# A change to a kernel

A Trainium2 kernel in Tile for eight cores. Each change is traced through the code before it is run; then its result is given, and at the end why.

## The inputs

From the reference program:

~~~python
kernel_name = 'mk_adj_resnorm_d2_adj_r2_5b0937'
~~~

The reference program's inputs, by name, type and shape, before any split over the cores:

~~~text
x: bfloat16 [16, 512, 128]
adj: bfloat16 [512, 512]
L0_gnn_W1: bfloat16 [256, 128]
L0_gnn_b1: bfloat16 [256]
L0_gnn_g1: bfloat16 [256]
L0_gnn_be1: bfloat16 [256]
L0_gnn_W2: bfloat16 [128, 256]
L0_gnn_b2: bfloat16 [128]
L0_gnn_g2: bfloat16 [128]
L0_gnn_be2: bfloat16 [128]
L1_gnn_alpha_train: bfloat16 [512]
L1_gnn_w: bfloat16 [128, 128]
L1_gnn_d: bfloat16 [128]
L1_gnn_fc_in_w: bfloat16 [128, 128]
L1_gnn_fc_in_b: bfloat16 [128]
~~~

## The kernel

This version passes the check below.

~~~python
import concourse.bass as bass
import concourse.tile as tile
from concourse import mybir
from concourse.kernels.custom_comms.operand import DstId, get_peer_info, remote_transfer
from concourse.libnrt import ArmIdentity
from math import comb
BF = mybir.dt.bfloat16
F32 = mybir.dt.float32
ALU = mybir.AluOpType
ACT = mybir.ActivationFunctionType
AX = mybir.AxisListType
EPS = 1e-5
DT = 0.125
SH = 0.125
GROUPS = [list(range(8))]
BY_LOGICAL = {ArmIdentity(k, n=128).logical: ArmIdentity(k, n=128).pa for k in range(128)}
def input_shard_spec():
    return {"x": (("core_a", "core_b", "hbm"), None, None)}
def kernel(tc, ins, outs):
    nc = tc.nc
    out = outs[0]
    V, S, P, T = nc.vector, nc.scalar, nc.gpsimd, nc.tensor
    with tc.sbuf_pool(name="c", bufs=1) as sb, tc.psum_pool(name="pm", bufs=8) as pm:
        def st(shape, dt, name):
            return sb.tile(shape, dt, name=name)
        def bank(nm, dt=F32):
            return pm.tile([128, 512 if dt == F32 else 1024], dt, name=nm, tag="bank")
        wn = st([128, 128], BF, "wn")
        vec = st([8, 128], BF, "vec")
        al = st([128, 4], BF, "al")
        A = st([128, 4, 512], BF, "A")
        X = st([128, 2, 512], BF, "X")
        w1n = st([128, 2, 128], BF, "w1n")
        w2n = st([128, 256], BF, "w2n")
        fcw = st([128, 128], BF, "fcw")
        ident = st([128, 128], BF, "ident")
        ident2 = st([128, 128], BF, "ident2")
        dI = st([128, 128], BF, "dI")
        ones = st([128, 128], BF, "ones")
        mones = st([128, 1], BF, "mones")
        Cb = st([128, 128], BF, "Cb")
        ex1 = st([128, 2, 3], F32, "ex1")
        ex2 = st([128, 3], F32, "ex2")
        ev1 = st([128, 8, 6], F32, "ev1")
        ev2 = st([128, 8, 3], F32, "ev2")
        GX2 = st([128, 8, 4, 64], BF, "GX2")
        GX3 = st([128, 8, 4, 64], BF, "GX3")
        G3 = st([128, 4, 512], BF, "G3")
        GM = st([128, 8, 9, 16], BF, "GM")
        every = [st([128, 8, 512], BF, f"every{b}") for b in range(2)]
        pid = nc.tensor.partition_id()
        pidp = nc.gpsimd.partition_id()
        PQ = st([128, 272], BF, "PQ")
        coefs = sorted({comb(k, j) for k in range(8) for j in range(k + 1)})
        sid = {c: st([128, 128], BF, f"sid{c}") for c in coefs + [9]}
        fcs = {c: st([128, 128], BF, f"fcs{c}") for c in sorted({comb(8, j) for j in range(9)})}
        with tc.collective(replica_groups=GROUPS, shared_outs=[ev1[:], ev2[:], GX2[:], GX3[:], GM[:], every[0][:], every[1][:]], sems=11) as cc, \
                tc.manual_schedule():
            S.preload_act_table_set("abs_reciprocal_sqrt_and_small")
            adj = ins["adj"].rearrange("(p k) m -> p k m", k=4)
            nc.sync.dma_start(A[:, 0:2, :], adj[:, 0:2, :])
            nc.scalar.dma_start(A[:, 2:4, :], adj[:, 2:4, :])
            nc.sync.dma_start(al[:], ins["L1_gnn_alpha_train"].rearrange("(p k) -> p k", k=4))
            nc.sync.dma_start(X[:], ins["x"].rearrange("b (p k) d -> p b (k d)", k=4))
            nc.sync.dma_start(w1n[:], ins["L0_gnn_W1"].rearrange("(c p) d -> p c d", c=2))
            nc.sync.dma_start(wn[:], ins["L1_gnn_w"][:, :])
            nc.sync.dma_start(vec[4:5, :], ins["L1_gnn_d"][:].unsqueeze(0))
            nc.sync.dma_start(vec[0:2, :], ins["L0_gnn_g1"].rearrange("(c p) -> c p", c=2))
            nc.sync.dma_start(vec[2:4, :], ins["L0_gnn_be1"].rearrange("(c p) -> c p", c=2))
            nc.sync.dma_start(vec[5:6, :], ins["L1_gnn_fc_in_b"][:].unsqueeze(0))
            nc.sync.dma_start(vec[6:7, :], ins["L0_gnn_g2"][:].unsqueeze(0))
            nc.sync.dma_start(vec[7:8, :], ins["L0_gnn_be2"][:].unsqueeze(0))
            V.memset(ones[:], 1.0)
            V.memset(mones[:], -1.0)
            mask = st([128, 128, 6], BF, "mask")
            V.memset(mask[:], 1.0)
            V.memset(ex1[:], 1.0)
            V.memset(ex2[:], 1.0)
            eps = st([128, 1], F32, "eps")
            V.memset(eps[:], EPS)
            re = st([128, 4], F32, "re")
            V.memset(re[:], 0.36787944117144233)
            P.affine_select(out=ident[:], in_=ones[:], compare_op=ALU.is_equal, fill=0.0, base=0,
                            pattern=[[-1, 128]], channel_multiplier=1)
            nc.gpsimd.dma_start(fcw[:], ins["L1_gnn_fc_in_w"][:, :])
            nc.gpsimd.dma_start(w2n[:], ins["L0_gnn_W2"][:, :])
            pid16 = pidp * 16
            wide = ones[:].unsqueeze(1).to_broadcast([128, 4, 128])
            def warm(n, nm, half=False):
                wb = bank(nm)
                for _ in range(n):
                    T.matmul(wb[:], lhsT=ones[:], rhs=wide, start=True, stop=True)
                if half:
                    T.matmul(wb[:, 0:256], lhsT=ones[:], rhs=wide[:, 0:2, :], start=True, stop=True)
            warm(5, "w0", True)
            A4 = A[:].rearrange("p k (q j) -> p k j q", j=4)
            rs = st([128, 4], F32, "rs")
            junkA = st([128, 512], BF, "junkA")
            Ad = st([128, 4, 128], BF, "Ad")
            dps = bank("dps")
            ats = [bank(f"at{j}", BF) for j in range(4)]
            V.tensor_scalar(Cb[:], ident[:], 1.0 / 128, None, ALU.subtract)
            V.tensor_scalar(mask[:, :, 3], ident[:], -1.0, 1.0, ALU.mult, ALU.add)
            V.tensor_scalar(dI[:], ident[:], -1.0, None, ALU.mult)
            V.tensor_scalar(ident2[:], ident[:], 2.0, None, ALU.mult)
            sl = list(sid)
            for c in sl[:10]:
                V.tensor_scalar(sid[c][:], Cb[:], DT * c, None, ALU.mult)
            junkV = st([128, 512], BF, "junkV")
            for k in (0, 2):
                P.affine_select(out=Ad[:, k, :], in_=A4[:, k, k, :], compare_op=ALU.is_equal, fill=0.0, base=0,
                                pattern=[[-1, 128]], channel_multiplier=1)
                S.activation(junkA[:], A[:, k, :], ACT.Copy, accum_out=rs[:, k:k + 1])
                V.tensor_tensor_reduce(junkV[:].rearrange("p (q j) -> p q j", j=4), A[:, k + 1, :].rearrange("p (q j) -> p q j", j=4),
                                       mask[:, :, 2 - k:6 - k], 1.0, 0.0, ALU.mult, ALU.add, rs[:, k + 1:k + 2])
            first = [True]
            def colsum(k):
                for j in range(4):
                    T.matmul(dps[:, j:j + 1], lhsT=A4[:, k, j, :], rhs=ones[:, 0:1], start=first[0], stop=False,
                             skip_group_check=True)
                    first[0] = False
            def tposeA(j, k):
                T.transpose(ats[j][:, k * 128:(k + 1) * 128], A4[:, k, j, :], ident[:])
            for k in range(2):
                colsum(k)
            for j, k in ((0, 0), (0, 1), (1, 0), (1, 1), (2, 0)):
                tposeA(j, k)
            for k in range(2, 4):
                colsum(k)
            tposeA(0, 2)
            for j in range(4):
                if j % 2 == 0:
                    T.matmul(dps[:, j:j + 1], lhsT=Ad[:, j, :], rhs=mones[:], start=False, stop=True, skip_group_check=True)
            for j in range(4):
                for k in range((3, 2, 1, 0)[j], 4):
                    tposeA(j, k)
            deg = st([128, 4], F32, "deg")
            dinv = st([128, 4], F32, "dinv")
            V.scalar_tensor_tensor(deg[:], dps[:, 0:4], 1.0, rs[:, 0:4], ALU.add, ALU.add)
            ab = st([128, 4], F32, "ab")
            S.activation(dinv[:], deg[:], ACT.Abs_reciprocal_sqrt)
            AT = st([128, 4, 512], BF, "AT")
            Xs = st([128, 2, 4, 128], BF, "Xs")
            Xv = X[:].rearrange("p b (k d) -> p b k d", k=4)
            dR = st([128, 4, 128], BF, "dR")
            def xs(E, b, k):
                E.tensor_scalar(Xs[:, b, k, :], Xv[:, b, k, :], dinv[:, k:k + 1], None, ALU.mult)
            def unself(k):
                P.tensor_tensor(A4[:, k, k, :], A4[:, k, k, :], ident[:], ALU.subtract)
            P.tensor_tensor(ab[:], re[:], al[:], ALU.pow)
            for k in range(2):
                S.activation(dR[:, k, :], ident[:], ACT.Copy, scale=dinv[:, k:k + 1])
            for j in range(2):
                V.tensor_copy(AT[:, j, :], ats[j][:, 0:512])
                xs(V, 0, j)
            for k in range(2, 4):
                V.tensor_scalar(dR[:, k, :], ident[:], dinv[:, k:k + 1], None, ALU.mult)
            xs(V, 0, 2)
            xs(P, 0, 3)
            V.tensor_copy(AT[:, 2, :], ats[2][:, 0:512])
            S.copy(AT[:, 3, :], ats[3][:, 0:512])
            for k in range(2):
                xs(P, 1, k)
            xs(V, 1, 2)
            V.tensor_scalar(ab[:], ab[:], 1.0, 2.0 / DT, ALU.add, ALU.mult)
            xs(V, 1, 3)
            V.reciprocal(ab[:], ab[:])
            G = st([128, 4, 512], BF, "G")
            G4 = G[:].rearrange("p k (q j) -> p k j q", j=4)
            for k in (0, 2, 1, 3):
                unself(k)
            drow = st([128, 512], F32, "drow")
            aggT = st([128, 2, 512], BF, "aggT")
            wT = st([128, 128], BF, "wT")
            w1T = st([128, 256], BF, "w1T")
            tp = bank("tp", BF)
            T.transpose(tp[:, 256:384], w1n[:, 0, :], ident[:])
            T.transpose(tp[:, 384:512], w1n[:, 1, :], ident[:])
            agg = [bank("agg0")]
            def agg_id(b, js=range(4)):
                for j in js:
                    T.matmul(agg[b][:, j * 128:(j + 1) * 128], lhsT=Xs[:, b, j, :], rhs=ident[:],
                             start=(j == 0), stop=False, skip_group_check=True)
            def agg_mm(b, j, stop=None):
                T.matmul(agg[b][:], lhsT=Xs[:, b, j, :], rhs=AT[:, j, :], start=False, stop=(j == 3) if stop is None else stop, skip_group_check=True)
            drp = bank("drp")
            for j in range(2):
                agg_id(0, (j,))
                agg_mm(0, j)
            T.matmul(drp[:], lhsT=ones[:], rhs=dR[:].rearrange("p k q -> p (k q)"), start=True, stop=True)
            T.transpose(tp[:, 0:128], wn[:], ident[:])
            agg_id(0, range(2, 4))
            agg_mm(0, 3, False)
            agg_mm(0, 2, True)
            S.copy(drow[:], drp[:])
            S.copy(w1T[:], tp[:, 256:512])
            for k in range(2):
                S.activation(G[:, k, :], A[:, k, :], ACT.Copy, scale=ab[:, k:k + 1])
            asum = st([128, 2], F32, "asum")
            ahl = st([128, 2], BF, "ahl")
            def scale_agg(b):
                V.tensor_tensor_reduce(aggT[:, b, :], agg[b][:], drow[:], 1.0, 0.0, ALU.mult, ALU.add, asum[:, b:b + 1])
            fm = st([128, 1], F32, "fm")
            fb = st([128, 1], F32, "fb")
            scale_agg(0)
            V.tensor_scalar(G[:, 2, :], A[:, 2, :], ab[:, 2:3], None, ALU.mult)
            agg.append(bank("agg1"))
            agg_id(1)
            for j in range(4):
                agg_mm(1, j)
            h1 = {}
            bs = st([128, 2, 2, 6], F32, "bs")
            def do_w1(b):
                for c in range(2):
                    h1[c, b] = bank(f"h1{c}{b}")
                    T.matmul(h1[c, b][:], lhsT=w1T[:, c * 128:(c + 1) * 128], rhs=aggT[:, b, :], start=True, stop=True)
            do_w1(0)
            tv = bank("tv", BF)
            T.transpose(tv[:, 0:8], vec[:], ident[0:8, 0:8])
            T.transpose(tv[:, 512:640], w2n[:, 0:128], ident[:])
            T.transpose(tv[:, 640:768], w2n[:, 128:256], ident[:])
            scale_agg(1)
            vc = st([128, 8], F32, "vc")
            ssq = st([128, 2], F32, "ssq")
            junk1 = st([128, 512], BF, "junk1")
            m2 = st([128, 1], F32, "m2")
            S.activation(junk1[:], h1[0, 0][:], ACT.Square, scale=1.0 / 32, accum_out=ssq[:, 0:1])
            S.copy(vc[:], tv[:, 0:8])
            S.copy(wT[:], tp[:, 0:128])
            dc = st([128, 1], F32, "dc")
            wTd = st([128, 128], BF, "wTd")
            do_w1(1)
            V.bn_stats(bs[:, 1, 0, :], h1[1, 0][:])
            P.tensor_copy(PQ[:, 0:16], Cb[:, bass.ds(pid16, 16)])
            P.tensor_tensor(asum[:, 0:1], asum[:, 0:1], asum[:, 1:2], ALU.add)
            P.tensor_copy(ahl[:, 0:1], asum[:, 0:1])
            P.tensor_tensor(ahl[:, 1:2], asum[:, 0:1], ahl[:, 0:1], ALU.subtract)
            P.tensor_scalar(dc[:], vc[:, 4:5], 0.0, 1.0, ALU.max, ALU.min)
            P.tensor_scalar(wTd[:], wT[:], dc[:], None, ALU.mult)
            smp = bank("smp")
            T.matmul(smp[:, 0:1], lhsT=w1T[:, 0:128], rhs=ahl[:, 0:1], start=True, stop=False)
            T.matmul(smp[:, 0:1], lhsT=w1T[:, 0:128], rhs=ahl[:, 1:2], start=False, stop=True)
            S.activation(junk1[:], h1[0, 1][:], ACT.Square, scale=1.0 / 32, accum_out=ssq[:, 1:2])
            S.activation(ex1[:, 0, 1:2], smp[:, 0:1], ACT.Copy, scale=1.0 / 1024)
            S.activation(m2[:], smp[:, 0:1], ACT.Square, scale=1.0 / 1024)
            xtp = bank("xtp", BF)
            for b in range(2):
                for k in range(4):
                    T.transpose(xtp[:, b * 512 + k * 128:b * 512 + (k + 1) * 128], Xv[:, b, k, :], ident[:])
            V.tensor_reduce(fm[:], fcw[:], AX.X, ALU.add)
            V.bn_stats(bs[:, 1, 1, :], h1[1, 1][:])
            V.scalar_tensor_tensor(ex1[:, 0, 2:3], ssq[:, 0:1], ssq[:, 1:2], m2[:], ALU.add, ALU.subtract)
            V.bn_aggr(ex1[:, 1, 1:3], bs[:, 1].rearrange("p b s -> p (b s)"))
            inc1 = cc.remote_dma_broadcast_einops(ev1[:], ex1[:].rearrange("p c s -> p (c s)"),
                                                  remote_sem=cc.sems[0], repeat="R p f -> S p R f")
            cc.wait_inc(cc.sems[0], inc1, acquire=[ev1[:]])
            wp = bank("wp")
            T.matmul(wp[:, 0:128], lhsT=wT[:], rhs=wTd[:], start=True, stop=False)
            T.matmul(wp[:, 0:128], lhsT=ident[:], rhs=dI[:], start=False, stop=True)
            D = st([128, 128], BF, "D")
            V.tensor_scalar(G[:, 3, :], A[:, 3, :], ab[:, 3:4], None, ALU.mult)
            hs = st([128, 2, 2, 512], BF, "hs")
            for c in range(2):
                S.activation(hs[:, c, c, :], h1[c, c][:], ACT.Copy, scale=vc[:, c:c + 1])
            V.tensor_scalar(hs[:, 1, 0, :], h1[1, 0][:], vc[:, 1:2], None, ALU.mult)
            S.activation(D[:], wp[:, 0:128], ACT.Copy, scale=DT)
            xT = st([128, 2, 512], BF, "xT")
            def evac_xT(b):
                S.activation(xT[:, b, :], xtp[:, b * 512:(b + 1) * 512], ACT.Identity, bias=vc[:, 7:8])
            evac_xT(0)
            GT = st([128, 4, 512], BF, "GT")
            gs = st([128, 2, 4, 64], BF, "gs")
            gts = [bank(f"gt{h}", BF) for h in range(2)]
            def tposeG(h):
                for jj in range(2):
                    for k in range(4):
                        o = jj * 512 + k * 128
                        T.transpose(gts[h][:, o:o + 128], G4[:, k, h * 2 + jj, :], ident[:])
            def evac_GT(h):
                S.copy(GT[:, 2 * h:2 * h + 2, :].rearrange("p j n -> p (j n)"), gts[h][:])
            tposeG(0)
            tposeG(1)
            warm(1, "w3")
            D2 = st([128, 128], BF, "D2")
            D4 = PQ[:, 64:192]
            def Pk(k):
                o = 16 * k if k < 4 else 128 + 16 * k
                return PQ[:, o:o + 16]
            P.tensor_scalar(fb[:], vc[:, 5:6], 1.0 / SH, None, ALU.mult)
            P.tensor_tensor(fm[:], fb[:], fm[:], ALU.subtract)
            P.tensor_scalar(fm[:], fm[:], 1.0 / 128, None, ALU.mult)
            for c in fcs:
                P.tensor_scalar(fcs[c][:], fcw[:], fm[:], float(c), ALU.add, ALU.mult)
            for c in sl[10:]:
                P.tensor_scalar(sid[c][:], Cb[:], DT * c, None, ALU.mult)
            def gpow(i):
                gp = bank(f"gp{i}")
                for j in range(4):
                    for k in range(4):
                        rhs = GT[:, k, bass.ds(pid * 64, 64)] if i == 0 else gs[:, 0, k, :]
                        T.matmul(gp[:, j * 64:(j + 1) * 64], lhsT=G4[:, k, j, :], rhs=rhs, start=(k == 0), stop=(k == 3))
                return gp
            p1 = wp
            T.matmul(p1[:, 144:160], lhsT=ident[:], rhs=Pk(0), start=True, stop=False, skip_group_check=True)
            T.matmul(p1[:, 144:160], lhsT=D[:], rhs=Pk(0), start=False, stop=True, skip_group_check=True)
            T.matmul(p1[:, 160:288], lhsT=ident2[:], rhs=D[:], start=False, stop=False, skip_group_check=True)
            T.matmul(p1[:, 160:288], lhsT=D[:], rhs=D[:], start=False, stop=True, skip_group_check=True)
            warm(2, "w4")
            mv1 = st([128, 2, 2], F32, "mv1")
            bv1 = st([128, 2], F32, "bv1")
            rs1 = st([128, 2], F32, "rs1")
            mg1 = st([128, 2], F32, "mg1")
            u1 = st([128, 2], F32, "u1")
            for c in range(2):
                V.bn_aggr(mv1[:, c, :], ev1[:, :, 3 * c:3 * c + 3])
            S.activation(rs1[:], mv1[:, :, 1], ACT.Abs_reciprocal_sqrt, bias=eps[:])
            V.tensor_tensor(mg1[:], mv1[:, :, 0], vc[:, 0:2], ALU.mult)
            V.scalar_tensor_tensor(bv1[:], mv1[:, :, 1], EPS, vc[:, 2:4], ALU.add, ALU.mult)
            for c in range(2):
                V.scalar_tensor_tensor(u1[:, c:c + 1], bv1[:, c:c + 1], rs1[:, c:c + 1], mg1[:, c:c + 1], ALU.mult, ALU.subtract)
            hT = st([128, 2, 2, 512], BF, "hT")
            w2s = st([128, 256], BF, "w2s")
            o2 = {}
            bs2 = st([128, 2, 6], F32, "bs2")
            def relu(c, b):
                if (c, b) == (0, 1):
                    S.activation(hT[:, c, b, :], h1[c, b][:], ACT.Relu, bias=u1[:, c:c + 1], scale=vc[:, c:c + 1])
                else:
                    V.tensor_scalar(hT[:, c, b, :], hs[:, c, b, :], u1[:, c:c + 1], 0.0, ALU.add, ALU.max)
            def do_w2(b):
                o2[b] = bank(f"o2{b}")
                for c in (b, 1 - b):
                    T.matmul(o2[b][:], lhsT=w2s[:, c * 128:(c + 1) * 128], rhs=hT[:, c, b, :], start=(c == b), stop=(c != b))
            for c in range(2):
                S.activation(w2s[:, c * 128:(c + 1) * 128], tv[:, 512 + c * 128:640 + c * 128], ACT.Copy, scale=rs1[:, c:c + 1])
            relu(0, 0)
            relu(1, 0)
            relu(1, 1)
            relu(0, 1)
            V.tensor_copy(GT[:, 3, :], gts[1][:, 512:1024])
            do_w2(0)
            do_w2(1)
            S.copy(Pk(1), p1[:, 144:160])
            S.copy(D2[:], p1[:, 160:288])
            p2 = bank("p2")
            T.matmul(p2[:, 0:32], lhsT=ident[:], rhs=PQ[:, 0:32], start=True, stop=False, skip_group_check=True)
            T.matmul(p2[:, 0:32], lhsT=D2[:], rhs=PQ[:, 0:32], start=False, stop=True, skip_group_check=True)
            T.matmul(p2[:, 32:160], lhsT=ident2[:], rhs=D2[:], start=False, stop=False, skip_group_check=True)
            T.matmul(p2[:, 32:160], lhsT=D2[:], rhs=D2[:], start=False, stop=True, skip_group_check=True)
            evac_GT(0)
            S.copy(GT[:, 2, :], gts[1][:, 0:512])
            S.copy(PQ[:, 32:192], p2[:, 0:160])
            evac_xT(1)
            gp0 = gpow(0)
            p3 = bank("p3")
            T.matmul(p3[:, 0:64], lhsT=ident[:], rhs=PQ[:, 0:64], start=True, stop=False)
            T.matmul(p3[:, 0:64], lhsT=D4, rhs=PQ[:, 0:64], start=False, stop=True)
            S.copy(PQ[:, 192:256], p3[:, 0:64])
            z = {}
            for b in range(2):
                for h in range(2):
                    z[b, h] = bank(f"z{b}{h}")
            def zx(b):
                for k in range(4):
                    T.matmul(z[b, k // 2][:, (k % 2) * 128:(k % 2 + 1) * 128], lhsT=xT[:, b, k * 128:(k + 1) * 128], rhs=Cb[:],
                             start=(k % 2 == 0), stop=False, skip_group_check=True)
            zx(0)
            zx(1)
            mp = bank("mp")
            def do_M(js):
                for j in js:
                    o = mp[:, j * 16:(j + 1) * 16]
                    for q in range(0, 8 - j):
                        cq = comb(q + j, j)
                        if j == 0 and q == 0:
                            cq = 9
                        T.matmul(o, lhsT=sid[cq][:], rhs=Pk(q), start=False, stop=False, skip_group_check=True)
                    T.matmul(o, lhsT=fcs[comb(8, j)][:], rhs=Pk(8 - j), start=(j == 8), stop=True, skip_group_check=True)
            p4 = bank("p4")
            T.matmul(p4[:, 0:16], lhsT=ident[:], rhs=Pk(4), start=True, stop=False)
            T.matmul(p4[:, 0:16], lhsT=D4, rhs=Pk(4), start=False, stop=True)
            do_M(range(8, 2, -1))
            V.bn_stats(bs2[:, 0, :], o2[0][:])
            V.bn_stats(bs2[:, 1, :], o2[1][:])
            V.bn_aggr(ex2[:, 1:3], bs2[:].rearrange("p b s -> p (b s)"))
            inc2 = cc.remote_dma_broadcast_einops(ev2[:], ex2[:], remote_sem=cc.sems[1], repeat="R p f -> S p R f")
            cc.wait_inc(cc.sems[1], inc2, acquire=[ev2[:]])
            os2 = st([128, 2, 512], BF, "os2")
            V.tensor_scalar(os2[:, 0, :], o2[0][:], vc[:, 6:7], None, ALU.mult)
            def Mf(j):
                return GM[:, :, j, :]
            mv2 = st([128, 2], F32, "mv2")
            s2 = st([128, 1], F32, "s2")
            mg2 = st([128, 1], F32, "mg2")
            V.bn_aggr(mv2[:], ev2[:])
            V.tensor_tensor(mg2[:], mv2[:, 0:1], vc[:, 6:7], ALU.mult)
            S.activation(s2[:], mv2[:, 1:2], ACT.Abs_reciprocal_sqrt, bias=eps[:])
            S.activation(os2[:, 1, :], o2[1][:], ACT.Copy, scale=vc[:, 6:7])
            S.copy(gs[:, 0, :, :].rearrange("p j c -> p (j c)"), gp0[:, 0:256])
            incg2 = cc.remote_dma_broadcast_einops(GX2[:].rearrange("p r j c -> p r (j c)"), gs[:, 0].rearrange("p j c -> p (j c)"),
                                                   remote_sem=cc.sems[2], repeat="R p f -> S p R f")
            cc.wait_inc(cc.sems[2], incg2, acquire=[GX2[:]])
            S.copy(Pk(8), p4[:, 0:16])
            oT = st([128, 2, 512], BF, "oT")
            def do_oT(b):
                V.tensor_scalar(oT[:, b, :], os2[:, b, :], mg2[:], None, ALU.subtract)
            do_oT(0)
            Cs = st([128, 128], BF, "Cs")
            V.tensor_scalar(Cs[:], Cb[:], s2[:], None, ALU.mult)
            def do_z(b):
                for k in range(4):
                    T.matmul(z[b, k // 2][:, (k % 2) * 128:(k % 2 + 1) * 128], lhsT=oT[:, b, k * 128:(k + 1) * 128], rhs=Cs[:],
                             start=False, stop=True, skip_group_check=True)
            def ln_stats(zd, za, ss, b6, ja):
                nd, na = len(zd), len(za)
                for g in range(max(nd, na)):
                    if g < nd:
                        V.bn_stats(b6[:, g, :], zd[g])
                    if g < na:
                        S.activation(ja[:], za[g], ACT.Square, scale=128 ** -0.5, accum_out=ss[:, nd + g, 1:2])
            def ln_aggr(nd, ss, b6):
                for g in range(nd):
                    V.bn_aggr(ss[:, g, :], b6[:, g, :])
            def blk(t, i):
                return t[:, i * 128:(i + 1) * 128]
            y = st([128, 2, 4, 128], BF, "y")
            do_z(0)
            gp1 = gpow(1)
            do_M((2, 1, 0))
            ssa = [st([128, 4, 2], F32, f"ssa{b}") for b in range(2)]
            b6a = [st([128, 2, 6], F32, f"b6a{b}") for b in range(2)]
            ja0 = st([128, 128], BF, "ja0")
            def a_stats(b, dve=True, act=True):
                ln_stats([blk(z[b, 0], i) for i in range(2) if dve], [blk(z[b, 1], i) for i in range(2) if act],
                         ssa[b] if dve else ssa[b][:, 2:4, :], b6a[b], ja0)
            def a_norm(b):
                for k in range(2):
                    V.tensor_scalar(y[:, b, k, :], blk(z[b, 0], k), ssa[b][:, k, 1:2], SH, ALU.mult, ALU.add)
                    S.activation(y[:, b, k + 2, :], blk(z[b, 1], k), ACT.Copy, bias=SH, scale=ssa[b][:, k + 2, 1:2])
            a_stats(0)
            ln_aggr(2, ssa[0], b6a[0])
            S.activation(ssa[0][:, :, 1], ssa[0][:, :, 1], ACT.Abs_reciprocal_sqrt, bias=eps[:])
            do_oT(1)
            do_z(1)
            a_norm(0)
            a_stats(1, act=False)
            ln_aggr(2, ssa[1], b6a[1])
            Ms = st([128, 144], BF, "Ms")
            S.copy(Ms[:], mp[:, 0:144])
            incm = cc.remote_dma_broadcast_einops(GM[:].rearrange("p r j e -> p r (j e)"), Ms[:],
                                                  remote_sem=cc.sems[10], repeat="R p f -> S p R f")
            cc.wait_inc(cc.sems[10], incm, acquire=[GM[:]])
            a_stats(1, dve=False)
            S.copy(gs[:, 1, :, :].rearrange("p j c -> p (j c)"), gp1[:, 0:256])
            incg3 = cc.remote_dma_broadcast_einops(GX3[:].rearrange("p r j c -> p r (j c)"), gs[:, 1].rearrange("p j c -> p (j c)"),
                                                   remote_sem=cc.sems[3], repeat="R p f -> S p R f")
            cc.wait_inc(cc.sems[3], incg3, acquire=[GX3[:]])
            S.activation(ssa[1][:, :, 1], ssa[1][:, :, 1], ACT.Abs_reciprocal_sqrt, bias=eps[:])
            a_norm(1)
            U = st([128, 3, 2, 512], BF, "U")
            def do_u(i, b):
                up = bank(f"u{i}{b}")
                for j in (0, 2, 1, 3):
                    rhs = GT[:, j, :] if i == 1 else GX2[:, :, j, :]
                    T.matmul(up[:], lhsT=y[:, b, j, :], rhs=rhs, start=(j == 0), stop=(j == 3))
                if i == 1:
                    V.tensor_copy(U[:, i, b, :], up[:])
                else:
                    S.copy(U[:, i, b, :], up[:])
            def do_yT(b):
                yp = bank(f"yp{b}", BF)
                for k in range(4):
                    T.transpose(yp[:, k * 128:(k + 1) * 128], y[:, b, k, :], ident[:])
                V.tensor_copy(U[:, 0, b, :], yp[:, 0:512])
            Zp = {}
            Zs = {}
            def reg(stage, b, k):
                if (stage, b) == (0, 1):
                    return blk(Zp[stage, b, k], 0)
                return blk(Zp[stage, b, k // 2], k % 2)
            def do_m(stage, b, ks=range(4), ii=range(3)):
                own = (stage, b) == (0, 1)
                for k in ks:
                    if ii[0] == 0 and (own or k % 2 == 0):
                        Zp[stage, b, k if own else k // 2] = bank(f"Z{stage}{b}{k}")
                for i in ii:
                    for k in ks:
                        T.matmul(reg(stage, b, k), lhsT=U[:, i, b, k * 128:(k + 1) * 128], rhs=Mf(3 * stage + i),
                                 start=((own or k % 2 == 0) and i == 0), stop=(stage == 2 and i == 2), skip_group_check=True)
            def do_app(stage, b, ks=range(4)):
                for k in ks:
                    for j in range(4):
                        T.matmul(reg(stage, b, k), lhsT=G3[:, j, k * 128:(k + 1) * 128], rhs=Zs[stage + 1, b][:, j, :], start=False, stop=(j == 3),
                                 skip_group_check=True)
            def evac(stage, b):
                zs = Zs[stage, b] = st([128, 4, 128], BF, f"Zs{stage}{b}")
                V.tensor_copy(zs[:, 0:2, :].rearrange("p k e -> p (k e)"), Zp[stage, b, 0][:, 0:256])
                S.copy(zs[:, 2:4, :].rearrange("p k e -> p (k e)"), Zp[stage, b, 1][:, 0:256])
            o_sb = [st([128, 4, 128], BF, f"o_sb{b}") for b in range(2)]
            ov = out.rearrange("(r b) (p k) d -> p r b (k d)", b=2, k=4)
            def gather(b, pieces):
                flat = o_sb[b][:].rearrange("p k d -> p (k d)")
                parts = [(1, 4), (4, 8)]
                for arm in tc.SwitchCoreId([mybir.EngineType.Pool, mybir.EngineType.SP], n=128):
                    r = arm.logical % 8
                    pa0 = BY_LOGICAL[arm.logical - r]
                    for lo, hi, *sems in pieces:
                        for (q0, q1), sem in zip(parts, sems):
                            if q0 <= r < q1:
                                cc.remote_dma_fused([remote_transfer(
                                    dst_ids=[DstId(rid=pa0.rid, pnc=pa0.pnc)], dma_engine_mask=get_peer_info(arm.pa, pa0).peer_dma_mask,
                                    remote_sem=cc.sems[sem].sem, src=flat[:, lo:hi], dst=every[b][:, r, lo:hi])])
                    if r == 0:
                        for lo, hi, *sems in pieces:
                            for (q0, q1), sem in zip(parts, sems):
                                total = sum(bin(get_peer_info(BY_LOGICAL[arm.logical + q], pa0).peer_dma_mask).count("1") for q in range(q0, q1))
                                cc.wait_inc(cc.sems[sem], total, acquire=[every[b][:, q0:q1, lo:hi]], expected_ns=1500)
                                nc.sync.dma_start(ov[:, q0:q1, b, lo:hi], every[b][:, q0:q1, lo:hi])
            do_u(1, 0)
            do_yT(0)
            do_u(2, 0)
            do_u(1, 1)
            do_m(2, 0)
            evac(2, 0)
            for j in range(4):
                (P if j < 2 else V).tensor_copy(G3[:, j, :].rearrange("p (r c) -> p r c", r=8), GX3[:, :, j, :])
            do_yT(1)
            do_m(1, 0)
            do_app(1, 0)
            evac(1, 0)
            do_m(0, 0)
            do_app(0, 0)
            ss0 = st([128, 4, 2], F32, "ss0")
            b60 = st([128, 2, 6], F32, "b60")
            ln_stats([reg(0, 0, 0), reg(0, 0, 1)], [reg(0, 0, 2), reg(0, 0, 3)], ss0, b60, ja0)
            ln_aggr(2, ss0, b60)
            S.activation(ss0[:, :, 1], ss0[:, :, 1], ACT.Abs_reciprocal_sqrt, bias=eps[:])
            do_u(2, 1)
            for k in range(2):
                V.tensor_scalar(o_sb[0][:, k, :], reg(0, 0, k), ss0[:, k, 1:2], None, ALU.mult)
                S.activation(o_sb[0][:, k + 2, :], reg(0, 0, k + 2), ACT.Copy, scale=ss0[:, k + 2, 1:2])
            nc.sync.dma_start(ov[:, 0, 0, :], o_sb[0][:].rearrange("p k d -> p (k d)"))
            gather(0, [(0, 512, 4, 5)])
            do_m(2, 1, ii=(0, 1))
            do_m(1, 1, ii=(0, 1))
            do_m(2, 1, ii=(2,))
            evac(2, 1)
            do_m(1, 1, ii=(2,))
            do_m(0, 1, ii=(0,))
            do_app(1, 1)
            evac(1, 1)
            do_m(0, 1, ii=(1, 2))
            do_app(0, 1)
            ssf = st([128, 4, 2], F32, "ssf")
            b6f = st([128, 4, 6], F32, "b6f")
            def f_std(h):
                sv = ssf[:, 2 * h:2 * h + 2, 1]
                S.activation(sv, sv, ACT.Abs_reciprocal_sqrt, bias=eps[:])
            def f_norm(k):
                if k % 2 == 0:
                    V.tensor_scalar(o_sb[1][:, k, :], reg(0, 1, k), ssf[:, k, 1:2], None, ALU.mult)
                else:
                    S.activation(o_sb[1][:, k, :], reg(0, 1, k), ACT.Copy, scale=ssf[:, k, 1:2])
            V.bn_stats(b6f[:, 0, :], reg(0, 1, 0))
            S.activation(ja0[:], reg(0, 1, 1), ACT.Square, scale=128 ** -0.5, accum_out=ssf[:, 1, 1:2])
            V.bn_aggr(ssf[:, 0, :], b6f[:, 0, :])
            f_std(0)
            for k in (2, 3):
                V.bn_stats(b6f[:, k, :], reg(0, 1, k))
            f_norm(0)
            f_norm(1)
            for k in (2, 3):
                V.bn_aggr(ssf[:, k, :], b6f[:, k, :])
            f_std(1)
            f_norm(2)
            f_norm(3)
            nc.sync.dma_start(ov[:, 0, 1, :], o_sb[1][:].rearrange("p k d -> p (k d)"))
            gather(1, [(0, 256, 6, 7), (256, 512, 8, 9)])
~~~

## The check

Each version is built for the chip and then run in the instruction-level simulator with its race detector on. The run must end, and the outputs must be finite and agree with the reference within bounds. A version can fail by a data race, a semaphore race, a deadlock, NaN or inf, wrong values, a read of memory that it has not written, or a refusal by the build. The simulator fills memory that was never written with NaN and refuses most reads of bytes that still belong to an earlier tile. Tile gives a tile its slot at its first write; tiles of one tag take their slots in the order in which the code first writes them, while other ready work may be reordered; a deadlock over slots is found when the kernel is built.

## Change 1, to the kernel above

~~~diff
--- before.py
+++ after.py
@@ -265,9 +265,10 @@
             V.tensor_scalar(hs[:, 1, 0, :], h1[1, 0][:], vc[:, 1:2], None, ALU.mult)
             S.activation(D[:], wp[:, 0:128], ACT.Copy, scale=DT)
             xT = st([128, 2, 512], BF, "xT")
-            def evac_xT(b):
-                S.activation(xT[:, b, :], xtp[:, b * 512:(b + 1) * 512], ACT.Identity, bias=vc[:, 7:8])
-            evac_xT(0)
+            xTf = xT[:].rearrange("p b n -> p (b n)")
+            def evac_xT(lo, hi):
+                S.activation(xTf[:, lo:hi], xtp[:, lo:hi], ACT.Identity, bias=vc[:, 7:8])
+            evac_xT(0, 256)
             GT = st([128, 4, 512], BF, "GT")
             gs = st([128, 2, 4, 64], BF, "gs")
             gts = [bank(f"gt{h}", BF) for h in range(2)]
@@ -348,14 +349,24 @@
             T.matmul(p2[:, 32:160], lhsT=ident2[:], rhs=D2[:], start=False, stop=False, skip_group_check=True)
             T.matmul(p2[:, 32:160], lhsT=D2[:], rhs=D2[:], start=False, stop=True, skip_group_check=True)
             evac_GT(0)
+            S.copy(PQ[:, 32:192], p2[:, 0:160])
             S.copy(GT[:, 2, :], gts[1][:, 0:512])
-            S.copy(PQ[:, 32:192], p2[:, 0:160])
-            evac_xT(1)
-            gp0 = gpow(0)
+            evac_xT(256, 1024)
             p3 = bank("p3")
             T.matmul(p3[:, 0:64], lhsT=ident[:], rhs=PQ[:, 0:64], start=True, stop=False)
             T.matmul(p3[:, 0:64], lhsT=D4, rhs=PQ[:, 0:64], start=False, stop=True)
-            S.copy(PQ[:, 192:256], p3[:, 0:64])
+            mp = bank("mp")
+            def do_M(js):
+                for j in js:
+                    o = mp[:, j * 16:(j + 1) * 16]
+                    for q in range(0, 8 - j):
+                        cq = comb(q + j, j)
+                        if j == 0 and q == 0:
+                            cq = 9
+                        T.matmul(o, lhsT=sid[cq][:], rhs=Pk(q), start=False, stop=False, skip_group_check=True)
+                    T.matmul(o, lhsT=fcs[comb(8, j)][:], rhs=Pk(8 - j), start=(j == 8), stop=True, skip_group_check=True)
+            do_M(range(8, 2, -1))
+            gp0 = gpow(0)
             z = {}
             for b in range(2):
                 for h in range(2):
@@ -366,25 +377,15 @@
                              start=(k % 2 == 0), stop=False, skip_group_check=True)
             zx(0)
             zx(1)
-            mp = bank("mp")
-            def do_M(js):
-                for j in js:
-                    o = mp[:, j * 16:(j + 1) * 16]
-                    for q in range(0, 8 - j):
-                        cq = comb(q + j, j)
-                        if j == 0 and q == 0:
-                            cq = 9
-                        T.matmul(o, lhsT=sid[cq][:], rhs=Pk(q), start=False, stop=False, skip_group_check=True)
-                    T.matmul(o, lhsT=fcs[comb(8, j)][:], rhs=Pk(8 - j), start=(j == 8), stop=True, skip_group_check=True)
             p4 = bank("p4")
             T.matmul(p4[:, 0:16], lhsT=ident[:], rhs=Pk(4), start=True, stop=False)
             T.matmul(p4[:, 0:16], lhsT=D4, rhs=Pk(4), start=False, stop=True)
-            do_M(range(8, 2, -1))
             V.bn_stats(bs2[:, 0, :], o2[0][:])
             V.bn_stats(bs2[:, 1, :], o2[1][:])
             V.bn_aggr(ex2[:, 1:3], bs2[:].rearrange("p b s -> p (b s)"))
             inc2 = cc.remote_dma_broadcast_einops(ev2[:], ex2[:], remote_sem=cc.sems[1], repeat="R p f -> S p R f")
             cc.wait_inc(cc.sems[1], inc2, acquire=[ev2[:]])
+            V.tensor_copy(PQ[:, 192:256], p3[:, 0:64])
             os2 = st([128, 2, 512], BF, "os2")
             V.tensor_scalar(os2[:, 0, :], o2[0][:], vc[:, 6:7], None, ALU.mult)
             def Mf(j):
~~~

### Trace

1. The hunks, in order.
   - `evac_xT` becomes a range copy over `xTf`, and the early piece is columns 0:256 of `xtp`.
   - `S.copy(PQ[:, 32:192], ...)` moves ahead of the `GT[:, 2, :]` copy; the second `xT` piece is 256:1024.
   - `S.copy(PQ[:, 192:256], p3[:, 0:64])` is removed. `mp`, `do_M` and `do_M(range(8, 2, -1))` move up to follow the p3 matmuls, ahead of `gpow(0)`.
   - The old `mp`/`do_M` place, after `zx`, is emptied; `p4` stays there.
   - `V.tensor_copy(PQ[:, 192:256], p3[:, 0:64])` is added after the ev2 wait. Tag "bank" (8 slots) sees a new order of first writes.

2. xT ranges: is every column written before `zx`? 0:256 and 256:1024 cover all 1024 of `xTf`, which flattens `[128, 2, 512]` in the order of `xtp`'s `b * 512 + k * 128`. Both pieces precede `zx(0)`. A ScalarE read of bf16 PSUM is legal. Closed.

3. The PQ 32:192 copy needs only p2, whose matmuls stand above it. p3 reads `PQ[:, 0:64]` and `D4` = 64:192, all written by then. Closed.

4. What does the moved `do_M` read? `Pk(k)` starts at 16k for k < 4, else at 128+16k.
   - j=8: the q loop is empty, and `Pk(0)` is 0:16, written by P.
   - j=7: Pk(0), Pk(1).
   - j=5: Pk(0..2), Pk(3) = 48:64, written by the p2 copy.
   - j=4: Pk(0..3), and `Pk(4)` = 192:208.
   - j=3: Pk(0..4), and `Pk(5)` = 208:224.

   Who writes 192:256? The only writer is now the V copy, which stands later in the code than j=4, j=3 and also p4's `rhs=Pk(4)`. PQ is a bufs=1 tile and no memset touches it. Those matmuls therefore read bytes that were never written, and Tile records the V copy as a write after those reads, not before them. This is a definite fault if the kernel gets as far as running.

5. Does that write-after-read edge matter for slots? `V.tensor_copy` must wait for `do_M` j=4, j=3 and for p4's two matmuls on PE. It is also p3's last reader, so p3's bank is held until p4 has run.

6. First writes now run: o20, o21, p2, p3, mp, gp0, z00, z01, z10, z11, p4, gp1. p2 is freed by the PQ 32:192 copy on S. Is a slot free for z11? Holding banks when PE reaches it: o20, o21, p3, mp, gp0, z00, z01, z10. That is eight of eight. z11 is first written by `zx(1)` at k=2, before p4. One of the eight must be released without help from z11 or p4.
   - p3: released by the V copy, which waits for p4, behind z11 on PE.
   - o20: its last reader is `V.tensor_scalar(os2[:, 0, :], o2[0][:], ...)`, directly behind the V copy on the Vector queue.
   - o21: its last reader is `S.activation(os2[:, 1, :], ...)`, which follows `S.activation(s2[:], mv2...)`; `mv2` comes from `V.bn_aggr(mv2[:], ev2[:])`, also behind the V copy.
   - gp0: `S.copy(gs[:, 0, ...], gp0...)` is behind that same s2 activation on S.
   - mp: last used by `S.copy(Ms[:], mp...)`, far later, after `do_M((2, 1, 0))`.
   - z00, z01, z10: each is still to be accumulated by `do_z`, after p4 on PE.

   None can be released first. The cycle is z11 slot → V copy → p4 → z11.

7. Was the same count safe before? There p3 was freed by an S copy with no later PE dependency, so at z11 the live set was o20, o21, gp0 and the z banks: seven. p4 took the eighth slot, and mp waited for o20, whose V reader depended only on `bn_stats`, `bn_aggr` and the exchange. No cycle existed, so the new one comes from the moved copy and the earlier mp.

8. Could reordering break the cycle? If `os2[:, 0, :]` were hoisted above the blocked V copy, o20 would be freed for z11, and the later s2 chain could free more. The block is under `tc.manual_schedule()`, whose name suggests that each engine keeps the written order; its exact rule is not among the printed lines. The Trainium skill's statement (PSUM page) that VectorE and ScalarE queues are strict FIFO means a V copy once queued ahead holds back what follows.

9. The other moved pieces: `do_M` starts mp with j=8 `start=True` and then accumulates in disjoint 16-column ranges, as the later `(2, 1, 0)` call expects. The sid and fcs coefficients are built by P and V above. V reading fp32 PSUM and writing bf16 SBUF is legal. Nothing further.

10. Ranking: the slot cycle is met while the kernel is being built, ahead of any simulated read. If the builder hoists around the blocked copy, the read of `Pk(4)` and `Pk(5)` before any write comes next, seen as unwritten NaN bytes. No schedule gives a pass. The forecast is a deadlock over the bank slots.

Verdict before the run: it deadlocks (chance of passing: 2 in 100).

### Result

The version deadlocked.

~~~text
concourse.bass_interp.DeadlockException: Deadlock detected!
Tile z11_506 (needed by I-513, InstMatmult from kernel.py::376) is waiting for a slot of tag 'bank' of pool 'pm' (bufs=8); all of that tag's slots are held by gp0_486, mp_464, o20_444, o21_447, p3_461, z00_503, z01_504, z10_505.
If the tiles on a line above must be live at the same time, raise bufs= for their tag or give some of them another tag.
Core 0, ins I-514, InstMatmult from kernel.py::376 deadlocked waiting for instruction I-513, InstMatmult from kernel.py::376 to start in instruction I-514
Core 0, ins I-516, InstMatmult from kernel.py::381 deadlocked waiting for instruction I-514, InstMatmult from kernel.py::376 to start in instruction I-516
Core 0, ins I-516, InstMatmult from kernel.py::381 deadlocked waiting for instruction I-513, InstMatmult from kernel.py::376 to start in instruction I-516
Core 0, ins I-517, InstMatmult from kernel.py::382 deadlocked waiting for instruction I-513, InstMatmult from kernel.py::376 to start in instruction I-517
Core 0, ins I-517, InstMatmult from kernel.py::382 deadlocked waiting for instruction I-516, InstMatmult from kernel.py::381 to start in instruction I-517
Core 0, ins I-523, InstTensorCopy from kernel.py::388 deadlocked waiting for instruction I-516, InstMatmult from kernel.py::381 to complete in instruction I-523
Core 0, ins I-523, InstTensorCopy from kernel.py::388 deadlocked waiting for instruction I-517, InstMatmult from kernel.py::382 to complete in instruction I-523
Core 0, ins I-525, InstTensorScalarPtr from kernel.py::390 deadlocked waiting for instruction I-523, InstTensorCopy from kernel.py::388 to start in instruction I-525
Core 0, ins I-529, InstBNStatsAggregate from kernel.py::396 deadlocked waiting for instruction I-525, InstTensorScalarPtr from kernel.py::390 to start in instruction I-529
Core 0, ins I-530, InstTensorTensor from kernel.py::397 deadlocked waiting for instruction I-529, InstBNStatsAggreg
~~~

## Trying a fix

Step 6 found this cycle: z11_506 at line 376 lacks a slot, p4's I-516 and I-517 queue behind it, and the copy I-523 holding p3_461 waits for both. Step 4 names the root: the write of PQ 192:256 must precede do_M. The message is cut after I-530.

~~~diff
--- before.py
+++ after.py
@@ -356,4 +356,5 @@
             T.matmul(p3[:, 0:64], lhsT=ident[:], rhs=PQ[:, 0:64], start=True, stop=False)
             T.matmul(p3[:, 0:64], lhsT=D4, rhs=PQ[:, 0:64], start=False, stop=True)
+            V.tensor_copy(PQ[:, 192:256], p3[:, 0:64])
             mp = bank("mp")
             def do_M(js):
@@ -386,5 +387,4 @@
             inc2 = cc.remote_dma_broadcast_einops(ev2[:], ex2[:], remote_sem=cc.sems[1], repeat="R p f -> S p R f")
             cc.wait_inc(cc.sems[1], inc2, acquire=[ev2[:]])
-            V.tensor_copy(PQ[:, 192:256], p3[:, 0:64])
             os2 = st([128, 2, 512], BF, "os2")
             V.tensor_scalar(os2[:, 0, :], o2[0][:], vc[:, 6:7], None, ALU.mult)
~~~

The Vector copy now waits only for p3's matmuls, so Pk(4) and Pk(5) are written before do_M and p4 read them. At z11 seven banks are held: o20, o21, mp, gp0, z00, z01, z10. p4 is the ninth and waits for o20, whose reader os2 needs only the ev2 exchange. gp1 then gets the slot of o21, gp0 or p4. The remaining risk is an unforeseen queue dependency around that wait. Chance of passing: 92 in 100.

The patched version passed the check.

The run confirms the patched version in the simulator; it was not run on a chip. The patch cures both the cycle and the unwritten read, and keeps the early `do_M` and the copy on Vector. It gives up the copy's place behind the `ev2` exchange: `bn_stats` on `o2` now follows it. The forecast's "needs only the ev2 exchange" is false: `os2[:, 0, :]` reads only `o2[0]` and `vc`, and `cc.wait_inc` as called here holds no engine.

## Why change 1 failed

The rule, from the code and the message, is that a tile keeps its slot until its last access has run, and in this block each engine follows the written order. Before the change, the copy out of `p3` stood ahead of `zx`, `do_M` and `p4`, so it waited for none of them. The second fault's rule is that a read written ahead of the only write of its bytes gets no edge to that write.

On a chip. The build stops while the instructions are being ordered, so no program exists and nothing reaches a chip.

The trace in hindsight. The forecast was right. Step 6 decided it: its eight holders and its chain are those printed.

Step 7 has one false phrase: o20's reader "depended only on `bn_stats`, `bn_aggr` and the exchange". `V.tensor_scalar(os2[:, 0, :], ...)` reads only `o2[0]` and `vc`, not `ev2`, and `cc.wait_inc` as called here holds no engine, so the exchange did not gate it; its finding of no cycle stands.

Step 8 rested on the unprinted rule of `tc.manual_schedule()`. The message settles it: I-525 waits for I-523 to start, so nothing was hoisted.

Step 4's unwritten read was never reached in a run, but the code shows it; the patched version does not have it.

To carry over. When a copy out of a PSUM tile moves later, check that every read meant to see its result is still written after it. Then check whether anything the copy now waits for, by its data or by its engine's order, stands behind the first write of a tile that may need the slot, and recount the tag's live tiles at each first write.
